# A change to a kernel

A Trainium2 kernel in Tile. Each change is traced through the code before it is run; then its result is given, and at the end why.

## The reference

~~~python
import numpy as np
import jax
import jax.numpy as jnp
def _softmax(x, axis=-1):
    return jax.nn.softmax(x, axis=axis)
def _gelu(x):
    return jax.nn.gelu(x, approximate=True)
def _silu(x):
    return jax.nn.silu(x)
def _sigmoid(x):
    return jax.nn.sigmoid(x)
def _layernorm(x, axis=-1, eps=1e-05):
    m = jnp.mean(x, axis=axis, keepdims=True)
    v = jnp.var(x, axis=axis, keepdims=True)
    return (x - m) / jnp.sqrt(v + eps)
def _scatter_add(tgt, idx, src, axis=0):
    return tgt.at[idx].add(src)
def _segment_sum(src, seg, n):
    return jax.ops.segment_sum(src, seg, n)
kernel_name = 'mk_gnn_preln_d1_gnn_r8_e85c33'
def setup_inputs(seed: int=0):
    np.random.seed(seed)
    _w = jnp.asarray
    def _rec_inputs():
        import jax
        import jax.numpy as jnp
        _gk = jax.random.key(seed)
        x = -6.415e-05 + 1 * jax.random.normal(jax.random.fold_in(_gk, 1), (1250, 1024), jnp.float32)
        src = jax.random.randint(jax.random.fold_in(_gk, 2), (20000,), 0, 1250, jnp.int32)
        dst = jax.random.randint(jax.random.fold_in(_gk, 3), (20000,), 0, 1250, jnp.int32)
        _o = jnp.argsort(dst, stable=True)
        src = src[_o]
        dst = dst[_o]
        edge_type_8 = jax.random.randint(jax.random.fold_in(_gk, 12), (20000,), 0, 8, jnp.int32)
        return (x, src, dst, edge_type_8)
    x, src, dst, edge_type_8 = _rec_inputs()
    def _L0_gnn_setup():
        import jax, jax.numpy as jnp
        import numpy as np
        N, D, R, E = (1250, 1024, 8, 10000)
        def _rgcn(x, edge_index, edge_type, weight, root, bias):
            src, dst = (edge_index[0], edge_index[1])
            msgs = x[src]
            out = x @ root + bias
            n = x.shape[0]
            for r in range(weight.shape[0]):
                mask = (edge_type == r).astype(x.dtype)
                sums = jax.ops.segment_sum(msgs * mask[:, None], dst, num_segments=n)
                cnt = jax.ops.segment_sum(mask, dst, num_segments=n)
                mean = sums / jnp.maximum(cnt, 1.0)[:, None]
                out = out + mean @ weight[r]
            return out
        key = jax.random.key(seed)
        ks = jax.random.split(key, 8)
        s = 1.0 / np.sqrt(D)
        x = jax.random.normal(ks[0], (N, D), dtype=jnp.float32)
        edge_index = jax.random.randint(ks[1], (2, E), 0, N, dtype=jnp.int64)
        edge_type = jax.random.randint(ks[2], (E,), 0, R, dtype=jnp.int64)
        weight = jax.random.normal(ks[3], (R, D, D), dtype=jnp.float32) * s
        root = jax.random.normal(ks[4], (D, D), dtype=jnp.float32) * s
        bias = jnp.zeros((D,), dtype=jnp.float32)
        w_gate = jax.random.normal(ks[5], (2 * D, D), dtype=jnp.float32) * (1.0 / np.sqrt(2 * D))
        b_gate = jnp.zeros((D,), dtype=jnp.float32)
        return {'x': x, 'edge_index': edge_index, 'edge_type': edge_type, 'weight': weight, 'root': root, 'bias': bias, 'w_gate': w_gate, 'b_gate': b_gate}
    _L0_gnn_all = _L0_gnn_setup()
    _L0_gnn_in = {k: v for k, v in _L0_gnn_all.items() if k in ('weight', 'root', 'bias', 'w_gate', 'b_gate')}
    del _L0_gnn_all
    return {'x': x, 'src': src, 'dst': dst, 'edge_type_8': edge_type_8, 'L0_gnn_weight': _L0_gnn_in['weight'], 'L0_gnn_root': _L0_gnn_in['root'], 'L0_gnn_bias': _L0_gnn_in['bias'], 'L0_gnn_w_gate': _L0_gnn_in['w_gate'], 'L0_gnn_b_gate': _L0_gnn_in['b_gate']}
def reference(x, src, dst, edge_type_8, L0_gnn_weight, L0_gnn_root, L0_gnn_bias, L0_gnn_w_gate, L0_gnn_b_gate):
    import jax
    import jax.numpy as jnp
    def _L0_gnn_ref(x, edge_index, edge_type, weight, root, bias, w_gate, b_gate):
        import jax, jax.numpy as jnp
        import numpy as np
        N, D, R, E = (1250, 1024, 8, 10000)
        def _rgcn(x, edge_index, edge_type, weight, root, bias):
            src, dst = (edge_index[0], edge_index[1])
            msgs = x[src]
            out = x @ root + bias
            n = x.shape[0]
            for r in range(weight.shape[0]):
                mask = (edge_type == r).astype(x.dtype)
                sums = jax.ops.segment_sum(msgs * mask[:, None], dst, num_segments=n)
                cnt = jax.ops.segment_sum(mask, dst, num_segments=n)
                mean = sums / jnp.maximum(cnt, 1.0)[:, None]
                out = out + mean @ weight[r]
            return out
        u = _rgcn(x, edge_index, edge_type, weight, root, bias)
        z = jnp.concatenate([u, x], axis=1) @ w_gate + b_gate
        h = jnp.tanh(u) * z + x * (1.0 - z)
        return h
    edge_index = jnp.stack([src, dst])
    h = jnp.maximum(_layernorm(x, axis=-1), 0.0)
    x = x + _L0_gnn_ref(h, edge_index, edge_type_8, L0_gnn_weight, L0_gnn_root, L0_gnn_bias, L0_gnn_w_gate, L0_gnn_b_gate)
    return x
_drawn_inputs = setup_inputs
def setup_inputs(seed=0):
    import zlib
    import numpy as np
    out = dict(_drawn_inputs(seed))
    spreads = {'L0_gnn_bias': (0.0, 0.1), 'L0_gnn_b_gate': (0.0, 0.1)}
    factors = {}
    for name, (base, spread) in spreads.items():
        noise = np.random.default_rng([zlib.crc32(name.encode()), seed]).standard_normal(out[name].shape)
        drawn = base * np.exp(spread * noise) if base else spread * noise
        out[name] = jnp.asarray(drawn.astype(out[name].dtype))
    for name, factor in factors.items():
        out[name] = (out[name] * factor).astype(out[name].dtype)
    return out
~~~

## The kernel

This version passes the check below. Parts that the changes do not touch are left out, as marked.

~~~python
from contextlib import ExitStack
from itertools import zip_longest
import concourse.bass as bass
import concourse.tile as tile
from concourse import mybir
from concourse.masks import make_identity
from concourse._compat import with_exitstack
F32 = mybir.dt.float32
BF16 = mybir.dt.bfloat16
I32 = mybir.dt.int32
AF = mybir.ActivationFunctionType
OP = mybir.AluOpType
AX = mybir.AxisListType
EPS = 1e-5
@with_exitstack
def tile_rgcn_highway(
    ctx: ExitStack,
    tc: tile.TileContext,
    x: bass.AP,
    src: bass.AP,
    dst: bass.AP,
    etype: bass.AP,
# ... lines 23 to 28 left out
):
# ... lines 30 to 33 left out
    P = 128
    N, D = x.shape
    R = weight.shape[0]
    E = src.shape[0]
    KC = D // P
    KQ = KC // 2
    Q = D // 2
    H = Q // 2
    ND = -(-N // P)
    NP = ND // 2
    NCH = -(-E // P)
    EL = E - (NCH - 1) * P
    G = 3
    R0 = (0, 3, 6, R)
    K = ((20, 10, 8, 7, 7, 6, 5, 5, 4, 3), (20, 10, 8, 7, 7, 6, 5, 5, 4, 3),
         (16, 7, 6, 5, 4, 4, 3, 3, 2, 2))
    SLOTS = max(max(k) for k in K)
    WIDE = SLOTS + R
    MORE = 4
    KEYS = ND * P
    NHI = G * ND
    NTB = R * ND
    FAR = 1 << 20
    CG = 4
    GOT = 4
    UB = 4
    LATE = 4
    IDLE = 14
    A11, A12, A22, S1, S2, S3, S4 = range(7)
    A21 = S3
    no_wait = mybir.DependencyQuery.ANY_SYNC
    def nrows(d):
        return min(P, N - d * P)
    def block(d):
        return slice(d * P, d * P + nrows(d))
    def nedges(c):
        return P if c < NCH - 1 else EL
    const = ctx.enter_context(tc.tile_pool(name="const", bufs=1))
    keep = ctx.enter_context(tc.tile_pool(name="keep", bufs=1))
    wpool = ctx.enter_context(tc.tile_pool(name="wpool", bufs=1))
    rows = ctx.enter_context(tc.tile_pool(name="rows", bufs=4))
    dram = ctx.enter_context(tc.tile_pool(name="dram", bufs=1, space=bass.MemoryType.DRAM))
    psum = ctx.enter_context(tc.tile_pool(name="psum", bufs=1, space=bass.MemoryType.PSUM))
    h_dram = dram.tile([N, D], F32, name="h_dram")
    u_dram = [dram.tile([N, D], F32, name=f"u_dram{g}") for g in range(2)]
    hr_dram = dram.tile([N, D], F32, name="hr_dram")
    z_dram = dram.tile([N, D], F32, name="z_dram")
    xh_dram = dram.tile([N, D], F32, name="xh_dram")
    last_dram = dram.tile([N, D], F32, name="last_dram")
    keys_dram = dram.tile([NCH * P], I32, name="keys_dram")
    los_dram = dram.tile([NCH * P], I32, name="los_dram")
    y = [dram.tile([(R0[g + 1] - R0[g]) * N, D], F32, name=f"y{g}") for g in range(G)]
    table = dram.tile([G * KEYS * WIDE, 1], I32, name="table")
    table_more = dram.tile([G * KEYS * MORE, 1], I32, name="table_more")
    val_dram = dram.tile([G, KEYS], F32, name="val_dram")
    node_dram = [dram.tile([KEYS, 1], I32, name=f"node_dram{g}") for g in range(G)]
    def bank():
        return psum.tile([P, 512], F32, name="ps", bufs=6)
    wbuf = [wpool.tile([P, KQ, Q], F32, name=f"w{i}") for i in range(9)]
    class Factors:
        def __init__(self, w, old=None):
            self.w, self.old = w, old
        def load(self, i, j, to, queue=None):
            queue = queue or (nc.scalar if self.old else nc.sync)
            queue.dma_start(to, self.w[i * Q:(i + 1) * Q, j * Q:(j + 1) * Q]
                            .rearrange("(k p) n -> p k n", p=P))
            return to
        def load_first(self):
            old = self.old
            if old is None:
# ... lines 104 to 106 left out
                self.spare = free[7:]
            else:
                p = old.place
                self.place = dict(b11=old.spare[0], t3=old.spare[1], b22=p["b11"], t1=p["t1"],
# ... lines 111 to 116 left out
        def load_next(self):
            self.load(0, 1, self.place["t3"], nc.sync)
        def load_b22(self):
            self.load(1, 1, self.place["b22"])
        def load_b21(self):
            self.load(1, 0, self.place["b21"])
        def make_t1(self):
            p = self.place
            nc.vector.tensor_sub(p["t1"], p["t3"], p["b11"])
        def make_t2(self):
            p = self.place
            nc.vector.tensor_sub(p["t2"], p["b22"], p["t1"])
        def make_t3(self):
            p = self.place
            nc.vector.tensor_sub(p["t3"], p["b22"], p["t3"])
        def make_t4(self):
            p = self.place
            nc.vector.tensor_sub(p["t4"], p["b21"], p["t2"])
    class Second:
        def __init__(self, f, i):
# ... lines 137 to 146 left out
            self.a11, self.a12, self.a21, self.a22 = [
                h_op[i + o][:, A12, k:k + 2] for o in (0, 1) for k in (0, 2)]
        def right(self, k):
            to, a, b = ((self.t1, self.b12, self.b11), (self.t2, self.b22, self.t1),
                        (self.t3, self.b22, self.b12), (self.t4, self.b21, self.t2))[k]
            nc.vector.tensor_sub(to, a, b)
        def left(self):
            nc.vector.tensor_add(self.s1, self.a21, self.a22)
            nc.vector.tensor_sub(self.s2, self.s1, self.a11)
            nc.vector.tensor_sub(self.s3, self.a11, self.a21)
            nc.vector.tensor_sub(self.s4, self.a12, self.s2)
        def add(self, p, a, b, fresh=False):
            for k in range(2):
                nc.tensor.matmul(p, a[:, k, :], b[:, k, :], start=(fresh and k == 0),
                                 stop=(k == 1), skip_group_check=True)
        def first(self):
            self.b, self.c = [bank()[:, :H] for _ in range(2)]
            self.add(self.b, self.a11, self.b11, True)
            nc.scalar.copy(self.p1_p6[:, :H], self.b)
            self.add(self.c, self.s1, self.t1, True)
            nc.scalar.copy(self.p5, self.c)
        def sixth(self):
            self.add(self.b, self.s2, self.t2)
            nc.scalar.copy(self.p1_p6[:, H:], self.b)
            self.add(self.c, self.s4, self.b22)
        def seventh(self):
            self.add(self.b, self.s3, self.t3)
            nc.scalar.copy(self.p7, self.b)
        def fourth(self):
            self.add(self.b, self.a22, self.t4)
        def second(self):
            self.a = bank()[:, :H]
            self.add(self.a, self.a12, self.b21, True)
        def to_first(self, to):
            nc.vector.tensor_add(to[:, :Q], to[:, :Q], self.p1_p6)
            nc.vector.tensor_add(to[:, H:Q], to[:, H:Q], self.c)
        def second_to_first(self, to):
            nc.vector.tensor_add(to[:, :H], to[:, :H], self.a)
        def to_second(self, to):
            nc.vector.tensor_add(to[:, H:Q], to[:, H:Q], self.p5)
            nc.vector.tensor_add(to[:, H:Q], to[:, H:Q], self.p7)
        def fourth_to_second(self, to):
            nc.vector.tensor_add(to[:, :H], to[:, :H], self.b)
    def transposed(aop, part, of, n):
        for half, to in enumerate(((A11, A12), (A21, A22))[part]):
            p = bank().rearrange("p (k f) -> p k f", k=KQ)
            for i in range(KQ):
                k = KQ * half + i
                nc.tensor.transpose(p[:, i, :n], of[:n, k * P:(k + 1) * P], ident[:n, :n])
            copy = nc.vector.tensor_copy if half else nc.scalar.copy
            copy(aop[:, to, :, :n], p[:, :, :n])
            if n < P:
                nc.gpsimd.memset(aop[:, to, :, n:], 0.0)
    def left(aop, part=0):
        if part != 3:
            nc.vector.tensor_add(aop[:, S1], aop[:, A21], aop[:, A22])
            nc.vector.tensor_sub(aop[:, S2], aop[:, S1], aop[:, A11])
        if part != 1:
            nc.vector.tensor_sub(aop[:, S4], aop[:, A12], aop[:, S2])
            nc.vector.tensor_sub(aop[:, S3], aop[:, A11], aop[:, A21])
    def product(aop, w, to, between=lambda j: None, last=None, pieces=1, whole=True,
                fill=None, second=None, third=None):
        c11, c12 = to[0][:, :Q], to[0][:, Q:]
        c21, c22 = to[1][:, :Q], to[1][:, Q:]
        step = [0]
        def add(b, i, fresh=False, at=slice(0, Q)):
            for k in range(KQ):
                nc.tensor.matmul(b[:, at], aop[:, i, k, :], w.of[i][:, k, at],
                                 start=(fresh and k == 0), stop=(k == KQ - 1),
                                 skip_group_check=True)
        def done():
            between(step[0])
            step[0] += 1
        def filled(name):
            if fill and name in fill and fill[name]():
                done()
        def p3():
            add(c, S4)
            if third:
                third(c)
            else:
                nc.vector.tensor_add(c12, c12, c)
            done()
            filled("third")
        def p7():
            d = rows.tile([P, Q], F32, name="part", bufs=2)
            add(b, S3)
            nc.scalar.copy(d, b)
            nc.vector.tensor_add(c22, c22, d)
            done()
            filled("seventh")
            return d
        def p2():
            a = bank()
            add(a, A12, True)
            nc.vector.tensor_add(c11, c11, a)
            done()
        b, c = bank(), bank()
        add(b, A11, True)
        nc.scalar.copy(c11, b)
        done()
        filled("first")
        if second:
            second()
            p2()
        add(c, S1, True)
        nc.scalar.copy(c22, c)
        done()
        filled("fifth")
        add(b, S2)
        nc.scalar.copy(c12, b)
        done()
        filled("sixth")
        if whole and not third:
            p3()
            d = p7()
            if not second:
                p2()
        else:
            d = p7()
            if third:
                last(d, 0)
            p3()
        if pieces == 1:
            add(b, A22)
            if last:
                last(b, 0)
            else:
                nc.scalar.copy(c21, b)
        else:
            for j in reversed(range(pieces)):
                at = slice(j * Q // pieces, (j + 1) * Q // pieces)
                b = bank()
                add(b, A22, True, at)
                last(b[:, at], at.start, d[:, at])
        done()
        filled("fourth")
    mats = [weight[r] for r in range(R)] + [root, w_gate[D:, :], w_gate[:D, :]]
    ROOT = R
    NM = len(mats)
    fac = []
    for w in mats:
        fac.append(Factors(w, fac[-1] if fac else None))
    def paired(s, i):
        return s > 0 and i < NP // 2 * 2
    waiting = {}
    def step(s, i, between=lambda j: None, second=None):
        two = paired(s, i)
        t = [rows.tile([P, D], F32, name="row") for _ in range(2)]
        if two and i == 2:
            t.reverse()
        if two and i % 2 == 0:
            waiting[i] = Second(fac[s], i), t[0]
        def put(i, part, t):
            d = i + part * NP
            n = nrows(d)
            at = slice(d * P, d * P + n)
            if s >= ROOT:
                to = (hr_dram, z_dram)[s - ROOT][at, :]
                nc.vector.tensor_add(t, t, bias_bc)
            else:
                g = max(k for k in range(G) if R0[k] <= s)
                o = (s - R0[g]) * N + d * P
                to = y[g][o:o + n, :]
            nc.sync.dma_start(to, t[:n])
# ... lines 312 to 335 left out
        def sums(j):
            e = waiting[0][0]
            for k in range(4) if s > R0[1] and j == 0 else (j,) if s <= R0[1] and j < 4 else ():
                e.right(k)
            if j == (0 if s > R0[1] else 4):
                e.left()
        fill = {}
        if two:
# ... lines 344 to 353 left out
            elif i == 2:
                fill = dict(sixth=lambda: e.first(),
                            seventh=lambda: e.sixth(),
                            third=lambda: (e.seventh(), e.to_first(to), 0)[-1],
                            fourth=lambda: (e.fourth(), True))
            else:
                fill = dict(first=lambda: (e.to_second(t[0]), e.fourth_to_second(t[0]), 0)[-1],
                            sixth=lambda: (e.second(), True),
                            seventh=lambda: (e.second_to_first(to), put(i - 1, 0, to), 0)[-1])
        product(h_op[i], fac[s], t, between=beside, whole=not two, fill=fill, second=second)
        for part in range(2):
            if part or not two or i % 2:
                put(i, part, t[part])
    steps = iter([(s, i) for s in range(NM - 1) for i in range(NP)])
    ident = const.tile([P, P], F32, name="ident")
    make_identity(nc, ident)
    for _ in range(IDLE):
        nc.tensor.matmul(bank()[:, :P], ident, ident, start=True, stop=True)
    eps = const.tile([P, 1], F32, name="eps")
    nc.gpsimd.memset(eps, EPS)
    key_col = const.tile([P, NCH], F32, name="key_col")
    row_col = const.tile([P, NCH], I32, name="row_col")
    rank = const.tile([P, NCH], F32, name="rank")
    node = const.tile([P, G, ND], I32, name="node")
    node_key = const.tile([P, G, ND], I32, name="node_key")
    idx = const.tile([P, G, ND, WIDE], I32, name="idx")
    rcp = idx.bitcast(F32)[:, :, :, SLOTS:]
    w_of = const.tile([P, G, ND, SLOTS], F32, name="w_of")
    most = const.tile([P, 2], F32, name="most")
    ids = const.tile([P, ND], I32, name="ids")
    pos_i = const.tile([P, G, ND], I32, name="pos_i")
    n_pass = const.tile([1, 1], I32, name="n_pass")
    apart = const.tile([P, 1], F32, name="apart")
    h_op = [keep.tile([P, 7, KQ, P], F32, name=f"h_op{i}") for i in range(NP)]
    def rows_of(to, of, at):
        nc.gpsimd.indirect_dma_start(
            out=to, out_offset=None, in_=of,
            in_offset=bass.IndirectOffsetOnAxis(ap=at, axis=0))
    def to_rows(of, frm, at, group):
        nc.gpsimd.memset(apart, 0.0)
        ins = nc.gpsimd.indirect_dma_start(
            out=of, out_offset=bass.IndirectOffsetOnAxis(ap=at, axis=0), in_=frm, in_offset=None)
        tc.declare_no_dep(ins.ins, query=no_wait, group=group, reason="rows differ")
        tc.add_to_no_dep_group(group, ins.ins)
    def slot_rows(g, of, to):
        for d in range(ND):
            rows_of(to[:, d, :], of, node_key[:, g, d:d + 1])
    def slot_weights(g, at, w, t, drc):
        n = at.shape[2]
        for r in range(R0[g], R0[g + 1]):
# ... lines 404 to 407 left out
            nc.vector.scalar_tensor_tensor(to, at, float((r - R0[g]) * N),
                                           by[:, :, None].to_broadcast([P, ND, n]),
                                           op0=OP.is_ge, op1=OP.mult)
            if r > R0[g]:
                nc.vector.tensor_add(w, w, t)
        nc.vector.scalar_tensor_tensor(w, at, float(FAR), w, op0=OP.is_lt, op1=OP.mult)
    table_rows = table.rearrange("(k s) o -> k (s o)", s=WIDE)
    more_rows = table_more.rearrange("(k s) o -> k (s o)", s=MORE)
    def rows_and_weights(g):
        for d in range(ND):
            ins = nc.gpsimd.indirect_dma_start(
                out=node_dram[g][:, :],
                out_offset=bass.IndirectOffsetOnAxis(ap=pos_i[:, g, d:d + 1], axis=0),
                in_=ids[:, d:d + 1], in_offset=None,
                bounds_check=KEYS - 1, oob_is_err=False)
            tc.declare_no_dep(ins.ins, query=no_wait, group="nodes", reason="places differ")
            tc.add_to_no_dep_group("nodes", ins.ins)
# ... lines 425 to 435 left out
    with ExitStack() as early:
        ix1 = early.enter_context(tc.tile_pool(name="ix1", bufs=1))
        first_part = early.enter_context(ExitStack())
        xpool = first_part.enter_context(tc.tile_pool(name="xpool", bufs=3))
        def load_x(i, part, t=None, pieces=1):
            d = i + part * NP
            n = nrows(d)
            if t is None:
                t = xpool.tile([P, D], F32, name="xt")
            for j in range(pieces):
                at = slice(j * D // pieces, (j + 1) * D // pieces)
                (nc.scalar if j else nc.sync).dma_start(t[:n, at], x[d * P:d * P + n, at])
            return t
        def scratch(i, part):
            return h_op[i][:, 2 * part:2 * part + 2].rearrange("p a k f -> p (a k f)")
        class Normed:
            def __init__(self, d, xt, ht):
                self.d, self.n, self.xt, self.ht = d, nrows(d), xt, ht
                self.st = xpool.tile([P, 2, 6], F32, name="st")
                self.mv, self.sd, self.rs, self.less = [
                    xpool.tile([P, w], F32, name=name)
                    for name, w in (("mv", 2), ("sd", 1), ("rs", 1), ("less", 1))]
            def stats(self, j):
                n = self.n
                nc.vector.bn_stats(self.st[:n, j, :], self.xt[:n, j * Q:(j + 1) * Q])
            def spread(self):
                n = self.n
                nc.vector.bn_aggr(self.mv[:n], self.st[:n].rearrange("p a b -> p (a b)"))
                nc.scalar.activation(self.sd[:n], self.mv[:n, 1:2], AF.Sqrt, bias=eps[:n])
            def scale(self):
                n = self.n
                nc.vector.reciprocal(self.rs[:n], self.sd[:n])
                nc.vector.scalar_tensor_tensor(self.less[:n], self.mv[:n, 0:1], -1.0, self.rs[:n],
                                               op0=OP.mult, op1=OP.mult)
            def relu(self, parts=1):
                n = self.n
                for j in range(parts):
                    at = slice(j * D // parts, (j + 1) * D // parts)
                    nc.scalar.activation(self.ht[:n, at], self.xt[:n, at], AF.Relu,
                                         scale=self.rs[:n], bias=self.less[:n])
            def store(self):
                at = slice(self.d * P, self.d * P + self.n)
                nc.sync.dma_start(h_dram[at, :], self.ht[:self.n])
            def with_x(self, to=None):
                n = self.n
                to = self.xt if to is None else to
                nc.vector.tensor_add(to[:n], self.xt[:n], self.ht[:n])
                nc.sync.dma_start(xh_dram[self.d * P:self.d * P + n, :], to[:n])
        def both(a, b):
            a.stats(0)
            a.stats(1)
            a.spread()
            b.stats(0)
            a.scale()
            a.relu()
            b.stats(1)
            b.spread()
            b.scale()
            b.relu()
        def factored(i, blocks):
            for part in range(2):
                transposed(h_op[i], part, blocks[part].ht, blocks[part].n)
        warm = xpool.tile([P, 1], F32, name="warm")
        x0 = [load_x(0, part, pieces=2) for part in range(2)]
# ... lines 500 to 504 left out
        x1 = [load_x(1, part, scratch(NP - 2, part)) for part in range(2)]
        x2 = [load_x(2, 0, h_op[2][:, S1:S2 + 1].rearrange("p a k f -> p (a k f)")), load_x(2, 1)]
        ix0 = first_part.enter_context(tc.tile_pool(name="ix0", bufs=1))
        far = ix0.tile([P, G * ND * WIDE // 4], I32, name="far")
# ... lines 509 to 511 left out
        for name, of, pad in (("dst", dst, G * KEYS), ("typ", etype, R), ("src", src, 0)):
            t = ix0.tile([P, 2, P], I32, name=f"e_{name}")
# ... lines 514 to 516 left out
                              of[P * P:(NCH - 1) * P].rearrange("(c p) -> c p", p=P))
            nc.sync.dma_start(t[C2 - 1:C2, 1, :EL], of[None, (NCH - 1) * P:])
            ed[name] = t
        for t in table.rearrange("(a p f) o -> a p (f o)", a=4, p=P):
            nc.sync.dma_start(t, far)
        b0 = [Normed(part * NP, x0[part], scratch(NP - 1, part)) for part in range(2)]
        for b in b0:
            b.stats(0)
            b.stats(1)
            b.spread()
            b.scale()
            if b is b0[0]:
                b.relu(2)
        transposed(h_op[0], 0, b0[0].ht, b0[0].n)
        b0[1].relu(2)
        fac[0].make_t1()
        def second_block():
            transposed(h_op[0], 1, b0[1].ht, b0[1].n)
            left(h_op[0], 1)
            fac[0].make_t2()
            left(h_op[0], 3)
            fac[0].make_t3()
        b1 = [Normed(1 + part * NP, x1[part], scratch(NP - 1 - part, 2)) for part in range(2)]
        for b in b0:
            b.store()
        tb_col = ix1.tile([P, NCH], F32, name="tb_col")
        less_lo = ix1.tile([P, NCH], F32, name="less_lo")
        hi_col = ix1.tile([P, NCH], F32, name="hi_col")
        first = ix1.tile([P, NCH], F32, name="first")
        io = ix1.tile([P, P], F32, name="io")
        pid = ix1.tile([P, 1], F32, name="pid")
        less_pid = ix1.tile([P, 1], F32, name="less_pid")
        before = ix1.tile([P, P], F32, name="before")
        runs = ix1.tile([P, NHI + NTB], F32, name="runs")
        def columns():
# ... lines 552 to 554 left out
            for name in ("dst", "typ", "src"):
                f[name] = ix0.tile([P, 2, P], F32, name=f"f_{name}")
                nc.vector.tensor_copy(f[name], ed[name])
            late = ix0.tile([P, 2, P], F32, name="late")
# ... lines 559 to 562 left out
            key = ix0.tile([P, 2, P], F32, name="key")
            nc.vector.scalar_tensor_tensor(key, late, float(KEYS), f["dst"],
                                           op0=OP.mult, op1=OP.add)
            key_i = ix0.tile([P, 2, P], I32, name="key_i")
            nc.vector.tensor_copy(key_i, key)
            lo_i = ix0.tile([P, 2, P], I32, name="lo_i")
# ... lines 569 to 573 left out
            blk_i = ix0.tile([P, 2, P], I32, name="blk_i")
            nc.vector.tensor_single_scalar(blk_i, ed["dst"], 7, op=OP.arith_shift_right)
            blk = ix0.tile([P, 2, P], F32, name="blk")
            nc.vector.tensor_copy(blk, blk_i)
            row = ix0.tile([P, 2, P], F32, name="row")
            nc.vector.scalar_tensor_tensor(row, f["typ"], float(N), f["src"],
                                           op0=OP.mult, op1=OP.add)
            for g in range(1, G):
                less = late
                nc.vector.tensor_scalar(less, f["typ"], float(R0[g]),
                                        float((R0[g - 1] - R0[g]) * N),
                                        op0=OP.is_ge, op1=OP.mult)
                nc.vector.tensor_add(row, row, less)
            tb = ix0.tile([P, 2, P], F32, name="tb")
            nc.vector.scalar_tensor_tensor(tb, f["typ"], float(ND), blk,
                                           op0=OP.mult, op1=OP.add)
            yield
            yield
# ... lines 592 to 597 left out
            kcol_i = ix0.tile([P, NCH], I32, name="kcol_i")
            nc.vector.tensor_copy(kcol_i, key_col)
            part_i = ix0.tile([P, NCH], I32, name="part_i")
            nc.vector.tensor_single_scalar(part_i, kcol_i, P - 1, op=OP.bitwise_and)
            nc.vector.tensor_single_scalar(less_lo, part_i, -1.0, op=OP.mult)
            nc.vector.tensor_single_scalar(part_i, kcol_i, 7, op=OP.arith_shift_right)
            nc.vector.tensor_copy(hi_col, part_i)
            nc.vector.tensor_single_scalar(first, key_col, float(WIDE), op=OP.mult)
            nc.gpsimd.iota(io, pattern=[[1, P]], base=0, channel_multiplier=0,
                           allow_small_or_imprecise_dtypes=True)
            nc.gpsimd.iota(pid, pattern=[[0, 1]], base=0, channel_multiplier=1,
                           allow_small_or_imprecise_dtypes=True)
            nc.vector.tensor_scalar(before, io, pid, None, op0=OP.is_lt)
            nc.vector.tensor_single_scalar(less_pid, pid, -1.0, op=OP.mult)
            yield
        def slots(ix):
            now = {}
            seen = {-1: ix.tile([P, CG, NHI + NTB], F32, name="seen", bufs=3)}
            nc.vector.memset(seen[-1][:, CG - 1, :], 0.0)
            ng = -(-NCH // CG)
            def chunks(j):
                return range(j * CG, min(j * CG + CG, NCH))
            def one_hots(j):
                c0, c1 = j * CG, chunks(j)[-1] + 1
                m = c1 - c0
                is_lo = ix.tile([P, CG, P], BF16, name="is_lo")
                for i in range(m):
                    nc.scalar.activation(is_lo[:, i, :], io, AF.Abs,
                                         bias=less_lo[:, c0 + i:c0 + i + 1])
                nc.scalar.activation(is_lo[:, :m, :], is_lo[:, :m, :], AF.Relu, scale=-1.0,
                                     bias=1.0)
                is_at = ix.tile([P, CG, NHI + NTB], BF16, name="is_at", bufs=4)
# ... lines 630 to 636 left out
            def count(j):
                cs, o = chunks(j), now[j]
                m = len(cs)
                p = psum.tile([P, CG, P], F32, name="ps_n", bufs=1)[:, :, :NHI + NTB]
                for i in range(m):
                    nc.tensor.matmul(p[:, i, :], o["is_lo"][:, i, :], o["is_at"][:, i, :],
                                     start=True, stop=True)
                seen[j] = ix.tile([P, CG, NHI + NTB], F32, name="seen", bufs=3)
                for i in range(m):
                    was = seen[j][:, i - 1, :] if i else seen[j - 1][:, CG - 1, :]
                    nc.vector.tensor_add(seen[j][:, i, :], was, p[:, i, :])
                if j == ng - 1:
                    nc.vector.tensor_copy(runs, seen[j][:, m - 1, :])
            def load_keys(j):
                c0, m = j * CG, len(chunks(j))
                for name, of in (("k_bc", keys_dram), ("l_bc", los_dram)):
                    t = now[j][name] = ix.tile([P, CG, P], I32, name=name, bufs=3)
                    nc.sync.dma_start(t[:, :m, :].rearrange("p c e -> p (c e)"),
                                      of[None, c0 * P:(c0 + m) * P].to_broadcast([P, m * P]))
            def as_int(j):
                m = len(chunks(j))
                s_i = now[j]["s_i"] = ix.tile([P, CG, NHI], I32, name="s_i")
                nc.scalar.copy(s_i[:, 0, :], seen[j - 1][:, CG - 1, :NHI])
                if m > 1:
                    nc.scalar.copy(s_i[:, 1:m, :], seen[j][:, :m - 1, :NHI])
            def split(j):
                m, o = len(chunks(j)), now[j]
                s_2 = o["s_2"] = ix.tile([P, CG, 2, NHI], I32, name="s_2")
                for a, mask in enumerate((-P, P - 1)):
                    nc.vector.tensor_single_scalar(s_2[:, :m, a, :], o["s_i"][:, :m, :], mask,
                                                   op=OP.bitwise_and)
            def as_bf16(j):
                m, o = len(chunks(j)), now[j]
                s_b = o["s_b"] = ix.tile([P, CG, 2, NHI], BF16, name="s_b")
                nc.scalar.copy(s_b[:, :m], o["s_2"][:, :m])
            def to_los(j):
                m, o = len(chunks(j)), now[j]
                to_lo = o["to_lo"] = ix.tile([P, CG, P], BF16, name="to_lo")
                nc.scalar.activation(to_lo[:, :m, :], o["l_bc"][:, :m, :], AF.Abs, bias=less_pid)
                nc.scalar.activation(to_lo[:, :m, :], to_lo[:, :m, :], AF.Relu, scale=-1.0,
                                     bias=1.0)
            def place(j):
# ... lines 679 to 681 left out
                p = psum.tile([P, 512], F32, name="ps_q", bufs=1)
# ... lines 683 to 687 left out
                own = ix.tile([P, CG, 2, NHI], F32, name="own", bufs=1)
# ... lines 689 to 691 left out
                o2 = ix.tile([P, CG], F32, name="o2")
                nc.vector.reduce_sum(o2[:, :m], own[:, :m].rearrange("p c a b -> p c (a b)"),
                                     axis=AX.X)
                for i, c in enumerate(cs):
                    junk = ix.tile([P, P], F32, name="junk", bufs=1)
# ... lines 697 to 700 left out
                over = ix.tile([P, CG], F32, name="over")
                nc.vector.tensor_single_scalar(over[:, :m], rank[:, c0:c1], float(SLOTS),
                                               op=OP.is_ge)
                at = ix.tile([P, CG], F32, name="at")
                nc.vector.tensor_add(at[:, :m], first[:, c0:c1], rank[:, c0:c1])
                at_i = ix.tile([P, CG], I32, name="at_i")
# ... lines 707 to 725 left out
        def order():
            with tc.tile_pool(name="sort", bufs=1) as sp:
                nc.gpsimd.iota(ids, pattern=[[P, ND]], base=0, channel_multiplier=1)
                ids_f = sp.tile([P, ND], F32, name="ids_f")
                nc.vector.tensor_copy(ids_f, ids)
                val = sp.tile([P, NHI], F32, name="val")
# ... lines 732 to 735 left out
                v_bc = sp.tile([P, G, KEYS], F32, name="v_bc")
# ... lines 737 to 739 left out
                rc = sp.tile([P, ND, R], F32, name="rc")
# ... lines 741 to 749 left out
                one = sp.tile([P, 1], F32, name="one")
# ... lines 751 to 753 left out
                pos = sp.tile([P, NHI], F32, name="pos")
                def places(g):
                    for d in range(ND):
                        c = g * ND + d
                        junk = sp.tile([P, KEYS], BF16, name="junk")
                        nc.vector.scalar_tensor_tensor(
                            junk, v_bc[:, g, :], val[:, c:c + 1], one.to_broadcast([P, KEYS]),
                            op0=OP.is_gt, op1=OP.mult, accum_out=pos[:, c:c + 1])
                        if d % 2:
                            yield
                    nc.vector.tensor_copy(pos_i[:, g, :], pos[:, g * ND:(g + 1) * ND])
# ... lines 765 to 772 left out
        def norms():
# ... lines 774 to 817 left out
            for part in range(2):
                ht = xpool.tile([P, D], F32, name="xt") if part else scratch(NP - 1, 1)
# ... lines 820 to 832 left out
        def index():
            for _ in zip_longest(norms(), columns()):
                yield
            with tc.tile_pool(name="ix", bufs=2) as ix:
                yield from slots(ix)
            yield from order()
# ... lines 839 to 842 left out
            def on(j):
                if s > 0 and (i, j) in ((0, 0), (NP - 1, 5)):
                    return
                if going[0]:
                    going[0] = next(todo, 0) is None
            step(s, i, on, second_block if (s, i) == (0, 0) else None)
    with ExitStack() as edges_part:
        gpool = edges_part.enter_context(tc.tile_pool(name="gpool", bufs=GOT))
        upool = edges_part.enter_context(tc.tile_pool(name="upool", bufs=UB))
        bias_bc = edges_part.enter_context(tc.tile_pool(name="bpool", bufs=1)).tile(
            [P, D], F32, name="bias_bc")
        nc.sync.dma_start(bias_bc, bias[None, :].to_broadcast([P, D]))
        small = edges_part.enter_context(tc.tile_pool(name="small", bufs=1))
        t_w = small.tile([P, ND, SLOTS], F32, name="t_w")
        drc = small.tile([P, ND], F32, name="drc")
        def weights(g):
            slot_weights(g, idx[:, g, :, :SLOTS], w_of[:, g], t_w, drc)
        fresh = [GOT]
        def got():
            t = gpool.tile([P, D], F32, name="got")
            if fresh[0]:
                nc.gpsimd.memset(t, 0.0)
                fresh[0] -= 1
            return t
        def add_slot(u, g, d, k, at, w, first=False):
            n = nrows(d)
            t = got()
            nc.gpsimd.indirect_dma_start(
                out=t[:n], out_offset=None, in_=y[g][:, :],
                in_offset=bass.IndirectOffsetOnAxis(ap=at[:n, d, k:k + 1], axis=0),
                bounds_check=y[g].shape[0] - 1, oob_is_err=False)
            w = w[:n, d, k:k + 1]
            if first:
                nc.vector.tensor_scalar(u[:n], t[:n], w, None, op0=OP.mult)
            else:
                nc.vector.scalar_tensor_tensor(u[:n], t[:n], w, u[:n], op0=OP.mult, op1=OP.add)
        us = {}
        def new_u(d, of=None, g=0):
            n = nrows(d)
            u = upool.tile([P, D], F32, name="u")
            if of is not None:
                rows_of(u[:n], of[:, :], node[:n, g, d:d + 1])
            return u
        def edges(g, blocks, to, late=0):
# ... lines 887 to 906 left out
        def u_back(g):
            def to(d, u):
                n = nrows(d)
                to_rows(u_dram[g][:, :], u[:n], node[:n, g, d:d + 1], f"u{g}")
            return to
        def spread(e, total, parts):
            said = [0, 0]
            def between(j):
                said[0] += 1
                while said[1] < min(total, -(-total * said[0] // parts)):
                    next(e, None)
                    said[1] += 1
                if said[0] == parts:
                    for _ in e:
                        pass
            return between
        def passes_needed():
            far_k = small.tile([P, NHI], F32, name="far_k")
# ... lines 925 to 936 left out
            top = const.tile([1, 2], F32, name="top")
# ... lines 938 to 941 left out
            top_i = const.tile([1, 2], I32, name="top_i")
# ... lines 943 to 946 left out
        def beside(e, total, s, i, last):
            between = spread(e, total, 7 * ((last - s) * NP + NP - i))
            while s <= last:
                step(s, i, between)
                s, i = next(steps, (NM, 0))
            return s, i
# ... lines 953 to 956 left out
        def other_groups():
            for g in range(1, G):
                yield from rows_and_weights(g)
                yield
                yield
                weights(g)
                yield
        def with_others(e):
            others = other_groups()
            for k, _ in enumerate(e):
                yield
                if k % 2:
                    next(others, None)
            for _ in others:
                pass
# ... lines 972 to 974 left out
        def with_passes(e):
            passes = passes_needed()
            for _ in e:
                next(passes, None)
                yield
# ... lines 980 to 986 left out
        with tc.If(passes > 0):
            def further(g, d, ks, at, w):
                n = nrows(d)
                u = upool.tile([P, D], F32, name="u")
                rows_of(u[:n], u_dram[-1][:, :], node[:n, g, d:d + 1])
                for k in ks:
                    add_slot(u, g, d, k, at, w)
                nc.gpsimd.indirect_dma_start(
                    out=u_dram[-1][:, :],
                    out_offset=bass.IndirectOffsetOnAxis(ap=node[:n, g, d:d + 1], axis=0),
                    in_=u[:n], in_offset=None)
# ... lines 998 to 1003 left out
            def part_of(n):
                used[0] += n
                return scratch[:, used[0] - n:used[0]]
# ... lines 1007 to 1037 left out
        LG = G - 1
        HELD = 4
        def to_last(d, u):
            n = nrows(d)
            nc.sync.dma_start(last_dram[d * P:d * P + n, :], u[:n])
        def add_hr(d, u):
            n = nrows(d)
            t = got()
            rows_of(t[:n], hr_dram[:, :], node[:n, LG, d:d + 1])
            us[d] = u
            return lambda: nc.vector.tensor_add(u[:n], u[:n], t[:n])
        def place_of(what, i, part):
            o = ("z", "d").index(what)
            if i % 2:
                w = fac[NM - 1].spare[o].rearrange("p k n -> p (k n)")
                return w[:, part * D:(part + 1) * D]
            return h_op[2 + o][:, 2 * part:2 * part + 2].rearrange("p a k f -> p (a k f)")
        def pair(i):
            return [(part, 2 * i + part, nrows(2 * i + part)) for part in range(2)]
        hs, xhs, adds, outs = {}, {}, [], []
        def scatter_outs():
            while outs:
                d, t = outs.pop(0)
                n = nrows(d)
                to_rows(out, t[:n], node[:n, LG, d:d + 1], "out")
        PIECES = ((2, Q), (4, H), (4, 0))
        piece_at = small.tile([P, len(PIECES)], I32, name="piece_at")
# ... lines 1065 to 1067 left out
        def scatter_piece(o, t):
            m = dict((o, m) for m, o in PIECES)[o]
            k = PIECES.index((m, o))
            n = nrows(ND - 1)
            to_rows(out.rearrange("n (m c) -> (n m) c", m=m), t[:n, o:o + D // m],
                    piece_at[:n, k:k + 1], "out")
# ... lines 1074 to 1100 left out
        def gate_load(i, j):
            if j == 0:
                for part, d, n in pair(i):
                    u = new_u(d)
                    nc.sync.dma_start(u[:n], last_dram[d * P:d * P + n, :])
                    adds.append(add_hr(d, u))
            elif j == 2:
                while adds:
                    adds.pop(0)()
# ... lines 1110 to 1114 left out
            def beside_h(j):
                between(j)
                if (s, i, j) == (ROOT + 1, 0, 0):
                    nc.sync.dma_start(bias_bc, b_gate[None, :].to_broadcast([P, D]))
                if (s, i) == (NM - 2, NP - 1):
                    gate_u(0, j)
            step(s, i, beside_h)
            s, i = next(steps, (NM, 0))
        for i in range(NP):
            t = [rows.tile([P, D], F32, name="row") for _ in range(2)]
            def finish(part, of, c0, more=None):
                d = 2 * i + part
                n = nrows(d)
                at = slice(c0, c0 + of.shape[-1])
                to = t[part][:n, at]
                if more is None:
                    nc.vector.tensor_mul(to, of[:n], place_of("d", i, part)[:n, at])
                    nc.vector.tensor_add(to, to, place_of("z", i, part)[:n, at])
                else:
                    nc.vector.tensor_mul(more[:n], of[:n], place_of("d", i, part)[:n, at])
                    nc.vector.tensor_add(to, to, more[:n])
# ... lines 1136 to 1165 left out
            def finish_last(of, c0, more=None):
                finish(1, of, c0, more)
                if more is not None:
                    scatter_piece(c0, t[1])
# ... lines 1170 to 1173 left out
            else:
                product(h_op[i % 2], fac[NM - 1], t, between=beside_last, last=finish_last,
                        pieces=2, second=lambda: None,
                        third=lambda c: finish(0, c, Q, rows.tile([P, Q], F32, name="part",
                                                                  bufs=2)))
_INS = ["x", "src", "dst", "edge_type_8", "L0_gnn_weight", "L0_gnn_root", "L0_gnn_bias",
        "L0_gnn_w_gate", "L0_gnn_b_gate"]
def kernel(**inputs):
# ... lines 1182 to 1186 left out
    for name in _INS:
        a = _np.ascontiguousarray(inputs[name])
        arrays[f"in_{name}_dram"] = a
        args.append(nc.dram_tensor(f"in_{name}_dram", a.shape, mybir.dt.from_np(a.dtype),
                                   kind="ExternalInput").ap())
    args.append(nc.dram_tensor("out_0_dram", inputs["x"].shape, F32, kind="ExternalOutput").ap())
# ... lines 1193 to 1197 left out
~~~

## The check

Each version is built for the chip and then run in the instruction-level simulator with its race detector on. The run must end, and the outputs must be finite and agree with the reference within bounds. A version can fail by a data race, a semaphore race, a deadlock, NaN or inf, wrong values, a read of memory that it has not written, or a refusal by the build. The simulator fills memory that was never written with NaN and refuses most reads of bytes that still belong to an earlier tile. Tile gives a tile its slot at its first write; tiles of one tag take their slots in the order in which the code first writes them, while other ready work may be reordered; a deadlock over slots is found when the kernel is built.

## Change 1, to the kernel above

~~~diff
--- before.py
+++ after.py
@@ -58,7 +58,7 @@
     GOT = 4
     UB = 4
     LATE = 4
-    IDLE = 14
+    IDLE = 12
     A11, A12, A22, S1, S2, S3, S4 = range(7)
     A21 = S3
     no_wait = mybir.DependencyQuery.ANY_SYNC
@@ -187,14 +187,19 @@
             nc.vector.tensor_add(to[:, H:Q], to[:, H:Q], self.p7)
         def fourth_to_second(self, to):
             nc.vector.tensor_add(to[:, :H], to[:, :H], self.b)
-    def transposed(aop, part, of, n):
+    def transposed(aop, part, of, n, relu=False):
         for half, to in enumerate(((A11, A12), (A21, A22))[part]):
             p = bank().rearrange("p (k f) -> p k f", k=KQ)
             for i in range(KQ):
                 k = KQ * half + i
                 nc.tensor.transpose(p[:, i, :n], of[:n, k * P:(k + 1) * P], ident[:n, :n])
-            copy = nc.vector.tensor_copy if half else nc.scalar.copy
-            copy(aop[:, to, :, :n], p[:, :, :n])
+            to_n, p_n = aop[:, to, :, :n], p[:, :, :n]
+            if half and relu:
+                nc.vector.tensor_scalar_max(to_n, p_n, 0.0)
+            elif half:
+                nc.vector.tensor_copy(to_n, p_n)
+            else:
+                nc.scalar.activation(to_n, p_n, AF.Relu if relu else AF.Copy)
             if n < P:
                 nc.gpsimd.memset(aop[:, to, :, n:], 0.0)
     def left(aop, part=0):
@@ -467,6 +472,13 @@
                 nc.vector.reciprocal(self.rs[:n], self.sd[:n])
                 nc.vector.scalar_tensor_tensor(self.less[:n], self.mv[:n, 0:1], -1.0, self.rs[:n],
                                                op0=OP.mult, op1=OP.mult)
+            def centre(self, parts):
+                n = self.n
+                nc.vector.reciprocal(self.rs[:n], self.sd[:n])
+                for j in range(parts):
+                    at = slice(j * D // parts, (j + 1) * D // parts)
+                    nc.vector.tensor_scalar(self.ht[:n, at], self.xt[:n, at], self.mv[:n, 0:1],
+                                            self.rs[:n], op0=OP.subtract, op1=OP.mult)
             def relu(self, parts=1):
                 n = self.n
                 for j in range(parts):
@@ -524,13 +536,15 @@
             b.stats(0)
             b.stats(1)
             b.spread()
-            b.scale()
             if b is b0[0]:
-                b.relu(2)
-        transposed(h_op[0], 0, b0[0].ht, b0[0].n)
+                b.centre(2)
+            else:
+                b.scale()
+        transposed(h_op[0], 0, b0[0].ht, b0[0].n, True)
         b0[1].relu(2)
         fac[0].make_t1()
         def second_block():
+            nc.scalar.activation(b0[0].ht, b0[0].ht, AF.Relu)
             transposed(h_op[0], 1, b0[1].ht, b0[1].n)
             left(h_op[0], 1)
             fac[0].make_t2()
~~~

### Trace

1. The diff, hunk by hunk.
 - `IDLE` goes from 14 to 12: two fewer warm-up matmuls into `bank()` (tag `ps`, 6 slots).
 - `transposed` gains `relu`. The half-0 copy becomes `nc.scalar.activation` with Relu or Copy, and half 1 becomes `tensor_scalar_max` or `tensor_copy`; both read a PSUM bank and write `h_op`.
 - `Normed.centre` is new: it writes `rs` and `ht`, and reads `xt`, `mv` and `sd`.
 - The set-up loop: block 0 calls `centre(2)` in place of `scale()` and `relu(2)`; block 1 keeps `scale()`, with its `relu(2)` where it was. The first `transposed` passes `True`.
 - `second_block` starts with an in-place Relu over `b0[0].ht`.

2. Sizes. N = 1250 and P = 128 give ND = 10 and NP = 5; D = 1024, Q = 512, KQ = 4. `b0[0]` has d = 0 and `b0[1]` has d = 5; both have n = 128. `b0[0].ht` is `scratch(4, 0)`, that is `h_op[4][:, 0:2]` flattened to [128, 1024] fp32.

3. `IDLE`. Each idle matmul writes 128 columns with `start=True` into its own bank tile, and nothing printed reads them. Six slots rotate for 12 tiles as for 14. Closed.

4. Are the new operands legal? `tensor_scalar` in `centre` takes one SBUF tensor [128, 512] and two [128, 1] pointers, `mv[:, 0:1]` and `rs`. The Trainium skill's Vector engine page requires two [P, 1] scalars of one instruction to share a dtype, and both are F32. All start at partition 0, so no quadrant differs. `tensor_scalar_max` has one PSUM input and an SBUF output. The ScalarE evacuations also read PSUM and write SBUF. Legal.

5. Does `centre` read written bytes? `spread()` fills `mv` through `bn_aggr` and `sd` through the Sqrt activation just before. `centre` writes `rs` by `reciprocal`, then `ht` in columns 0:512 and 512:1024. Value: (x - mean) * rs, the layernorm without its maximum. `b0[0].less` is now never written, but only `scale` and `relu` name it, and neither is printed as called for `b0[0]` any more. No unwritten read is visible there.

6. Is the first operand still right? `transposed(h_op[0], 0, b0[0].ht, 128, True)` transposes signed values and rectifies during evacuation: half 0 to `A11` by Relu, half 1 to `A12` by max with 0.0. Maximum commutes with transposition, so `h_op[0][:, A11]` and `A12` hold what the earlier code gave. The default `relu=False` leaves `factored` and the second call as plain copies of blocks already rectified: `b0[1].relu(2)` is called before `second_block` transposes `b0[1].ht`. The matmul path holds.

7. Who else reads `b0[0].ht`? Two printed methods: `store`, which copies `self.ht[:self.n]` to `h_dram` rows 0 to 127, and `with_x`, which adds `ht` to `xt` for `xh_dram`. Both need the rectified h, since the reference has `h = jnp.maximum(_layernorm(x, axis=-1), 0.0)`.

8. When does the in-place Relu come relative to `store`? Suspicion: the store might see signed values. The order of the code is `centre(2)`; `transposed(..., True)`; `b0[1].relu(2)`; `make_t1()`; the definition of `second_block`, which runs nothing; the construction of `b1`; then `for b in b0: b.store()`. `second_block` is called only when it is handed over in `step(s, i, on, second_block if (s, i) == (0, 0) else None)`, further down after `index` is defined, and inside `product` at `if second: second()`, after the first product and its `done()`. So `b0[0].store()` is traced before the Relu.

9. Could scheduling make the store see the later Relu? No: the store reads `h_op[4][:, 0:2]` and the later activation writes the same bytes, a write after a read. Tile tracks that dependency and makes the Relu wait for the DMA's completion. The DMA therefore sees exactly what `centre` wrote, on every schedule. It is ordered, so there is no race; but the data are signed. For an element with normalised value -0.8, `h_dram` receives -0.8 where h is 0.

10. Does a later printed line rewrite `h_dram` rows 0 to 127? The only printed write to `h_dram` is `store`, and its only printed call for `b0` is that loop. Parts of `norms` are left out, and what they store or combine is not visible. The placing of `with_x` for `b0[0]` is there too: `on(0)` advances the generator before `second()`, so even `xh_dram` might be taken before the Relu, but this is not settled.

11. Does `h_dram` reach the output? Its readers lie in lines left out. The printed final stage is `finish`: output = product * `place_of("d")` + `place_of("z")`, and `hs` and `xhs` are gathered beside it. With out = x + h + z*(tanh(u) - h), the kernel needs h per node, separate from the sum in `xh_dram`, and `h_dram` is the DRAM buffer that holds h per node. If d is tanh(u) - h, a stored -0.8 changes the result by 0.8*z, with z of order 1. About half of the elements in 128 of 1250 rows would be hit.

12. The remaining places. The in-place Relu has identical input and output patterns on ScalarE, with one instruction over 1024 columns. The transposes of `ht` precede it as reads. `b1` uses `h_op[4][:, 4:6]` and `h_op[3][:, 4:6]`, disjoint from `h_op[4][:, 0:2]`. The norms scratch `scratch(4, 1)` is `h_op[4][:, 2:4]`, also disjoint. Slots of `less` are taken at a first write, so the unwritten one takes none. No cycle appears.

13. Weighing. The matmul operand stays correct, and no unordered access, unwritten read or illegal operand was found. The certain fault is the order in step 8: `store` sends block 0 to `h_dram` before the Relu that moved into `second_block`. The residual doubt is only the readers left out. The forecast is finite but wrong outputs in the rows of the first block.

Verdict before the run: it gives wrong values (chance of passing: 4 in 100).

### Result

The version gave wrong values.

~~~text
output 0 (1250, 1024): relative error 1.429e-01 (under 2e-2 is asked for); farthest at (17, 462): 18.121612548828125 for -1.5783486366271973
~~~

## Trying a fix

Step 8 found it: `b0[0].store()` precedes the Relu in `second_block`. Row 17 of the farthest element (17, 462) lies in block 0, rows 0 to 127; the kernel gives 18.12 for the reference's -1.578. Rectifying before the store loop also covers the `with_x` of step 10.

~~~diff
--- before.py
+++ after.py
@@ -545,5 +545,4 @@
         fac[0].make_t1()
         def second_block():
-            nc.scalar.activation(b0[0].ht, b0[0].ht, AF.Relu)
             transposed(h_op[0], 1, b0[1].ht, b0[1].n)
             left(h_op[0], 1)
@@ -552,4 +551,5 @@
             fac[0].make_t3()
         b1 = [Normed(1 + part * NP, x1[part], scratch(NP - 1 - part, 2)) for part in range(2)]
+        nc.scalar.activation(b0[0].ht, b0[0].ht, AF.Relu)
         for b in b0:
             b.store()
~~~

The in-place Relu now follows the transposes of the signed block in program order and precedes `store` and everything the generator does, so `h_dram` and `xh_dram` both take rectified values. `centre` and the rectifying evacuation stay. No tile, slot or DMA is added, and Tile tracks the write after the transposes' reads. The remaining risk is a left-out line that uses `b0[0].less` or a second fault hidden by the first; both look unlikely. Chance of passing: 94 in 100.

The patched version passed the check.

The run confirms that rectifying `ht` before the store loop is enough; the patched version was not run on a chip. It cures the fault and gives up only the Relu's place after the first product. That it also guards `with_x` for block 0 rests on left-out calls: the Relu is traced before any step of the generator, but no run shows that `xh_dram` was wrong before.

## Why change 1 failed

The rule, from the code and Tile's tracking: a read traced before a write gets the old bytes, and Tile's ordering of the two keeps that result on every schedule. In the first kernel `b.relu(2)` wrote rectified values into `ht` itself before the store. A chip would store the same signed values, since the order is in the program; not run there.

The trace in hindsight. The forecast was right. Step 8 decided it, with step 9 showing that Tile's ordering fixes the signed data in place rather than racing. Step 11 rested on left-out readers of `h_dram`; the failure supports it, and so does the repair, though the repair rectifies early for every later reader of `ht` and so does not single out the store. Step 10 left `with_x` for block 0 open, and it stays open for the same reason. Steps 3 to 6 and 12 found nothing else, and the patched version keeps the lower `IDLE`, `centre` and the rectifying evacuation.

To carry over. When a change moves a nonlinearity from a buffer's producer into one consumer plus a later in-place fix, list every other reader of that buffer and check that each one that needs the finished values is traced after the fix; Tile preserves the written order even when it carries unfinished values.
